# A change to a kernel

A Trainium2 kernel in Tile. Each change is traced through the code before it is run; then its result is given, and at the end why.

## The inputs

The reference program's inputs, by name, type and shape:

~~~text
x: float32 [2708, 128]
adj: float32 [2708, 2708]
L0_gnn_W: float32 [128, 128]
L0_gnn_b: float32 [128]
L1_gnn_Wq: float32 [1024, 128]
L1_gnn_Wk: float32 [1024, 128]
L1_gnn_Wv: float32 [1024, 128]
L1_gnn_Wo: float32 [128, 1024]
L2_gnn_W_n: float32 [128, 128]
L2_gnn_b_n: float32 [128]
L2_gnn_W_c: float32 [128, 128]
L2_gnn_b_c: float32 [128]
L2_gnn_gamma: float32 [128]
L2_gnn_beta: float32 [128]
L3_gnn_weight: float32 [128, 128]
L3_gnn_bias: float32 [128]
L3_gnn_w1: float32 [128, 256]
L3_gnn_b1: float32 [128]
~~~

## The kernel

This version passes the check below. Parts that the changes do not touch are left out, as marked.

~~~python
from contextlib import ExitStack
from itertools import chain
import concourse.bass as bass
import concourse.tile as tile
from concourse import mybir
from concourse.masks import make_identity
from concourse._compat import with_exitstack
FP = mybir.dt.float32
AF = mybir.ActivationFunctionType
ALU = mybir.AluOpType
AX = mybir.AxisListType
PSUM = bass.MemoryType.PSUM
DRAM = bass.MemoryType.DRAM
P = 128
BF = mybir.dt.bfloat16
BK = 512
HEAD = 8
GRP = 4
SLOT = 32
KS = 16
SEG = 5
CAND = 8 * SEG
ROOM = (16, 9, 8, 7, 7, 7, 6, 6, 6, 5, 5, 5, 5, 4, 4, 4, 4, 3, 3, 3, 2, 2)
STAY = 8
I32 = mybir.dt.int32
U32 = mybir.dt.uint32
MOST = 2.0**15
MAX_ADJ = 37
MAX_LOGIT = 0.225
C0, C1, C2, C3 = 0.99998689, 1.00002928, 0.502102, 0.16624528
F_ONE, B_ALL = 64, 5
LIN, XX, YY, XY, YYY, F_END = 1, 5, 15, 25, 41, 61
def _cuts(n, w):
    return [(s, min(w, n - s)) for s in range(0, n, w)]
# ... lines 35 to 57 left out
):
    nc = tc.nc
    N, C = x.shape
    assert C == P
    HD = wq.shape[0]
    assert HD == C * HEAD
    KC = HD // P
    NG = C // GRP
    rows = _cuts(N, P)
    NT = len(rows)
    NF = N // P
    REM = N - NF * P
    cols = _cuts(N, BK)
    NC = len(cols)
    assert NC <= 6
    assert NT == len(ROOM)
    EPS = 1e-5
    const = ctx.enter_context(tc.tile_pool(name="const", bufs=1))
    keep = ctx.enter_context(tc.tile_pool(name="keep", bufs=1))
    dram = ctx.enter_context(tc.tile_pool(name="dram", bufs=1, space=DRAM))
    ident = const.tile([P, P], FP, name="ident")
    make_identity(nc, ident)
    ones = const.tile([P, P], FP, name="ones")
    nc.gpsimd.memset(ones, 1.0)
    eps = const.tile([P, 1], FP, name="eps")
    nc.gpsimd.memset(eps, EPS)
    x_sb = keep.tile([P, NT, C], FP, name="x_sb")
    deg = keep.tile([P, NT], FP, name="deg")
    nc.gpsimd.memset(deg, 1.0)
    REC = 2 * KS + 1
    rec = keep.tile([P, NT, REC], I32, name="rec")
# ... lines 89 to 91 left out
    for t, (r0, _) in enumerate(rows):
        nc.gpsimd.iota(rec[:, t, 2 * KS :], pattern=[[0, 1]], base=r0, channel_multiplier=1)
    srt = keep.tile([P, NT, REC], I32, name="srt")
# ... lines 95 to 97 left out
    list_d = dram.tile([N, REC], I32, name="list_d")
    s_at = keep.tile([P, NT], I32, name="s_at")
    l_nbr = keep.tile([P, NT, KS], I32, name="l_nbr")
    l_val = keep.tile([P, NT, KS], FP, name="l_val")
    full = keep.tile([P, 1], FP, name="full")
    below = keep.tile([P, 2 * NT], FP, name="below")
    nc.gpsimd.memset(below, 0.0)
    ovf = keep.tile([1, 1], I32, name="ovf")
    few = keep.tile([P, 1], FP, name="few")
    flag = keep.tile([1, 2], I32, name="flag")
# ... lines 108 to 110 left out
    eighth = keep.tile([P, SEG], FP, name="eighth")
    nc.gpsimd.memset(eighth, 0.0)
    def neighbours(t, sz, a, pool, seg0, at48):
        cv = pool.tile([P, 2, CAND], FP, name="n_cv")
        ci = pool.tile([P, CAND], I32, name="n_ci")
# ... lines 116 to 122 left out
        pos = pool.tile([P, KS], I32, name="n_pos")
# ... lines 124 to 136 left out
        fl = pool.tile([P, CAND + KS], FP, name="n_fl")
# ... lines 138 to 141 left out
        hot = pool.tile([P, KS, CAND], FP, name="n_hot")
# ... lines 143 to 161 left out
        col = pool.tile([P, KS], FP, name="n_col")
        nc.vector.reduce_sum(col[:sz], hot[:sz, :, :SEG], axis=AX.X)
        nc.gpsimd.tensor_copy(nbr[:sz, t], col[:sz])
        yield
    def load_rows(eng, dst, src):
        if NF:
            eng.dma_start(dst[:, :NF], src[: NF * P].rearrange("(t p) c -> p t c", p=P))
        if REM:
            eng.dma_start(dst[:REM, NF], src[NF * P :])
    def store_rows(eng, dst, src):
        if NF:
            eng.dma_start(dst[: NF * P].rearrange("(t p) c -> p t c", p=P), src[:, :NF])
        if REM:
            eng.dma_start(dst[NF * P :], src[:REM, NF])
    load_rows(nc.sync, x_sb, x)
    pre = ExitStack()
    bp = pre.enter_context(tc.tile_pool(name="l01", bufs=1))
    hT = bp.tile([C, N], FP, name="hT")
    with ExitStack() as ph:
        lp = ph.enter_context(tc.tile_pool(name="l0", bufs=1))
        hp = ph.enter_context(tc.tile_pool(name="l0_h", bufs=3))
        np_ = ph.enter_context(tc.tile_pool(name="l0_n", bufs=2))
        ap = ph.enter_context(tc.tile_pool(name="l0_adj", bufs=4))
        tp = ph.enter_context(tc.tile_pool(name="l0_adjT", bufs=STAY))
        ps = ph.enter_context(tc.tile_pool(name="l0_ps", bufs=3, space=PSUM))
        pm = ph.enter_context(tc.tile_pool(name="l0_pm", bufs=2, space=PSUM))
        pa = ph.enter_context(tc.tile_pool(name="l0_pa", bufs=1, space=PSUM))
        def weight_turned(src, name):
            nat = ap.tile([P, KC, C], FP, name=f"{name}_nat", tag="a_nat")
            nc.sync.dma_start(nat, src.rearrange("(t p) c -> p t c", p=P))
            dst = bp.tile([P, HD], FP, name=name)
            for i0, iw in _cuts(KC, 4):
                pt = ps.tile([P, BK], FP, name="w_ps", tag="tr")
                for i in range(iw):
                    nc.tensor.transpose(pt[:, i * P : (i + 1) * P], nat[:, i0 + i], ident)
                nc.vector.tensor_copy(dst[:, i0 * P : (i0 + iw) * P], pt[:, : iw * P])
            return dst
        w0_sb = lp.tile([C, C], FP, name="w0_sb")
        nc.sync.dma_start(w0_sb, w0)
        b0_sb = lp.tile([P, C], FP, name="b0_sb")
        nc.sync.dma_start(b0_sb, b0.partition_broadcast(P))
        def rows_of_adj(t):
            r0, sz = rows[t]
            a = ap.tile([P, N], FP, name="a_nat", tag="a_nat")
            nc.sync.dma_start(a[:sz], adj[r0 : r0 + sz])
            return a
        def turned(t, a, both):
            sz = rows[t][1]
            at = tp.tile([P, NT, P], FP, name="a_tr")
            for m0, mw in _cuts(NT, 4):
                pt = ps.tile([P, 4, P], FP, name="a_ps", tag="tr")
# ... lines 213 to 224 left out
        dinv = lp.tile([P, NT], FP, name="dinv")
        fc = lp.tile([P, NT, C], FP, name="fc")
        junk = lp.tile([P, N], BF, name="junk")
        mv = lp.tile([P, NT, 2], FP, name="mv_0")
        nc.gpsimd.memset(mv, 1.0)
        with tc.manual_schedule():
# ... lines 231 to 235 left out
            for t, (_, sz) in enumerate(rows):
                st = hp.tile([P, nc.vector.BN_STATS_DIM], FP, name="ln_st")
                nc.vector.bn_stats(st[:sz], x_sb[:sz, t])
                nc.vector.bn_aggr(mv[:sz, t], st[:sz])
            rstd = lp.tile([P, NT], FP, name="rstd_0")
            nc.scalar.activation(rstd, mv[:, :, 1], AF.Sqrt, bias=eps)
            nc.vector.reciprocal(rstd, rstd)
            seg_i = lp.tile([P, SEG, 8], I32, name="seg_i")
            nc.gpsimd.iota(seg_i, pattern=[[seg_w, SEG], [0, 8]], base=0, channel_multiplier=0)
            seg0 = lp.tile([P, CAND], FP, name="seg0")
            nc.gpsimd.tensor_copy(seg0, seg_i.rearrange("p s e -> p (s e)"))
            at_i = lp.tile([P, CAND], I32, name="at_i")
            nc.gpsimd.iota(at_i, pattern=[[1, CAND]], base=0, channel_multiplier=0)
            at48 = lp.tile([P, CAND], FP, name="at48")
# ... lines 250 to 268 left out
            def normed_in(t0, tw):
                hg = hp.tile([P, 4, C], FP, name="h_1", bufs=2)
# ... lines 271 to 282 left out
                pt = ps.tile([P, BK], FP, name="ln_ps", tag="tr")
# ... lines 284 to 288 left out
                pf = ps.tile([P, 4, C], FP, name="fc_ps", tag="tr")
# ... lines 290 to 313 left out
            sums0 = [pa.tile([P, 4, C], FP, name=f"l0_s{g}") for g in range(-(-STAY // 4))]
# ... lines 315 to 363 left out
            rs1 = lp.tile([P, NT], FP, name="rs1")
            normed = []
            def normed_rows(t0, tw):
                hg = hp.tile([P, 4, C], FP, name="h_1", bufs=2)
                for t in range(t0, t0 + tw):
                    sz = rows[t][1]
                    st = hp.tile([P, nc.vector.BN_STATS_DIM], FP, name="ln_st")
# ... lines 371 to 387 left out
                pt = ps.tile([P, BK], FP, name="ln_ps", tag="tr")
# ... lines 389 to 396 left out
            def norm(n):
                for _ in range(n):
                    while normed and next(normed[0], "done") == "done":
                        normed.pop(0)
# ... lines 401 to 403 left out
            def product(t):
                sz = rows[t][1]
                at = there.pop(t)
                po = pm.tile([P, C], FP, name="l0_o", tag="mm")
                for m, (_, mz) in enumerate(rows):
                    nc.tensor.matmul(
                        po[:sz], at[:mz, m, :sz], fc[:mz, m], start=m == 0, stop=m == NT - 1
                    )
                return po
            def added(t, po):
                sz = rows[t][1]
                nc.vector.scalar_tensor_tensor(
                    x_sb[:sz, t], po[:sz], dinv[:sz, t : t + 1], x_sb[:sz, t],
                    ALU.mult, ALU.add,
                )
                if groups and sum(groups[0]) == t + 1:
                    normed.append(normed_rows(*groups.pop(0)))
            def positive(t):
                at = there.pop(t)
                for i, a in enumerate((at[:, :NF], at[:REM, NF:])):
                    n = a.shape[0]
                    nc.scalar.activation(
                        junk[:n, : a.shape[1] * P].rearrange("p (t c) -> p t c", c=P),
                        a, AF.Relu, scale=-1.0, accum_out=below[:n, 2 * t + i : 2 * t + i + 1],
                    )
            pos = {}
            positive(0)
            for t in range(STAY, NT):
# ... lines 432 to 434 left out
                sz = rows[t][1]
                if t not in early:
                    found.append([neighbours(t, sz, a, np_, seg0, at48), 0])
                    look(2)
# ... lines 439 to 458 left out
    di_d = dram.tile([N, 1], FP, name="di_d")
    di = keep.tile([P, NT, 1], FP, name="di")
# ... lines 461 to 464 left out
    VW = HEAD + 1
    QKV = 3 * HEAD + 1
    q_at, k_at, v_at = (slice(i * HEAD, (i + 1) * HEAD) for i in range(3))
    qkv_d = dram.tile([N * (P - 1) + NT * P, QKV], FP, name="qkv_d")
    o_d = dram.tile([N * P, HEAD], FP, name="o_d")
    q_n = dram.tile([NT * P, C, HEAD], FP, name="q_n")
    kv_n = dram.tile([NT * P, C, 2 * HEAD], FP, name="kv_n")
    more_n = dram.tile([NT * P, C, VW], FP, name="more_n")
    o_g = dram.tile([NG // 2, P, 2, GRP * NT * VW], FP, name="o_g")
    SHARED = 8
    WHOLE = N // NT
    LEFT = N - WHOLE * NT
    assert WHOLE < P and 0 < LEFT < NT
    USED = WHOLE + 1
    def load_group(eng, dst, g):
        for i in range(GRP):
            r0 = (g * GRP + i) * N
            eng.dma_start(
                dst[:, i].rearrange("p t k -> p (t k)"),
                qkv_d[r0 : r0 + P * NT].rearrange("(p t) k -> p (t k)", t=NT),
            )
    def store_heads(eng, h0, src):
        flat = o_d[h0 * N : (h0 + src.shape[1]) * N].rearrange("(i n) k -> i n k", n=N)
        even = WHOLE // 16 * 16
        for p0, p1, nt in ((0, even, NT), (even, WHOLE, NT), (WHOLE, WHOLE + 1, LEFT)):
            eng.dma_start(
                flat[:, p0 * NT : p0 * NT + (p1 - p0) * nt].rearrange(
                    "i (p t) k -> p i (t k)", t=nt
                ),
                src[p0:p1, :, :nt].rearrange("p i t k -> p i (t k)"),
            )
    def store_nodes(eng, dst, src):
        eng.dma_start(dst.rearrange("(p t) k -> p t k", t=NT), src)
    top = keep.tile([P, 4], FP, name="top")
    most2 = keep.tile([P, 2, C], FP, name="most2")
    x1_d = dram.tile([N, C], FP, name="x1_d")
    store_rows(nc.sync, x1_d, x_sb)
    def in_order(pool, ps):
        B = KS + 1
        cnt = pool.tile([P, NT], FP, name="s_cnt")
        on = pool.tile([P, NT, KS], FP, name="s_on")
        nc.vector.tensor_scalar(on, nval, 0.0, None, ALU.is_gt)
        nc.vector.reduce_sum(cnt, on, axis=AX.X)
        ki = pool.tile([P, B, NT], I32, name="s_ki")
        nc.gpsimd.iota(ki, pattern=[[-1, B], [0, NT]], base=KS, channel_multiplier=0)
        ui = pool.tile([P, P], I32, name="s_ui")
        nc.gpsimd.iota(ui, pattern=[[1, P]], base=0, channel_multiplier=-1)
        yield
        up = pool.tile([P, P], FP, name="s_up")
        nc.vector.tensor_copy(up, ui)
        nc.vector.tensor_scalar(up, up, 0.0, None, ALU.is_gt)
        is_in = pool.tile([P, B, NT], FP, name="s_in")
# ... lines 517 to 522 left out
        W = B * NT
        pt = ps.tile([P, BK], FP, name="s_tot", tag="tr")
        nc.tensor.matmul(pt[:, :W], ones, flat_in, start=True, stop=True)
        acc = [pool.tile([P, W], FP, name=f"s_acc{i}") for i in range(2)]
        nc.vector.memset(acc[0][:, :1], 0.0)
        nc.vector.tensor_copy(acc[0][:, 1:], pt[:, : W - 1])
        pt = ps.tile([P, BK], FP, name="s_pre", tag="tr")
        nc.tensor.matmul(pt[:, :W], up, flat_in, start=True, stop=True)
        pre = pool.tile([P, W], FP, name="s_before")
# ... lines 532 to 543 left out
        place = pool.tile([P, NT], FP, name="s_place")
# ... lines 545 to 548 left out
        yield
    def put_in_list(t):
        sz = rows[t][1]
        nc.gpsimd.indirect_dma_start(
            out=list_d,
            out_offset=bass.IndirectOffsetOnAxis(ap=s_at[:sz, t : t + 1], axis=0),
            in_=rec[:sz, t],
            in_offset=None,
        )
    W = keep.tile([P, B_ALL], FP, name="W")
    held = ctx.enter_context(tc.tile_pool(name="held", bufs=1, side="right"))
    fkp, fqp = ([held.tile([P, NT, 2, F_ONE], FP, name=f"f{e}{i}") for i in range(2)] for e in "kq")
    woT = held.tile([P, KC, C], FP, name="woT")
    wnT = held.tile([P, C], FP, name="wnT")
    wcT = held.tile([P, C], FP, name="wcT")
    w1T = held.tile([P, 2, C], FP, name="w1T")
    w3_sb = held.tile([C, C], FP, name="w3_sb")
    b3_sb = held.tile([1, C], FP, name="b3_sb")
    b1B = held.tile([P, C], FP, name="b1B")
    cb = held.tile([C, 4], FP, name="cb")
    bias, bc_sb, g_sb, be_sb = (cb[:, i : i + 1] for i in range(4))
    mv2 = held.tile([P, NT, 2], FP, name="mv2")
    nc.gpsimd.memset(mv2, 1.0)
    rs2 = held.tile([P, NT], FP, name="rs2")
    sh2 = held.tile([P, NT], FP, name="sh2")
    def late_weights(pool, psum):
        nat = pool.tile([P, 4, C], FP, name="l_nat")
# ... lines 576 to 581 left out
        wo_nat = pool.tile([P, HD], FP, name="wo_nat")
# ... lines 583 to 587 left out
        pt = psum.tile([P, 4, C], FP, name="l_tr", tag="mm")
# ... lines 589 to 595 left out
        for k0, kw in _cuts(KC, 4):
            pt = psum.tile([P, 4, C], FP, name="wo_tr", tag="mm")
# ... lines 598 to 601 left out
    def weights(pool, psum):
        r = pool.tile([1, 2, 2, F_ONE], FP, name="w_r")
        def put(row, v, o, n):
            nc.gpsimd.memset(r[:, row, :, o : o + n], v)
        def twos(row, v, o):
            put(row, 2.0 * v, o, 10)
            put(row, v, o + 3, 4)
# ... lines 609 to 632 left out
        pt = psum.tile([P, BK], FP, name="w_col", tag="mm")
# ... lines 634 to 645 left out
    early = att.enter_context(tc.tile_pool(name="early", bufs=1, side="right"))
    ps_m = att.enter_context(
        tc.tile_pool(name="l1_psm", bufs=1, space=PSUM, side="right")
    )
    D = C // 2
    NY = 2 * VW * B_ALL
    KV_BUFS = 2
    parts = [(0, NT // 2), (NT // 2, NT)]
    TM = max(b - a for a, b in parts)
    def features(mul, k, k2, f, most):
        T = k.shape[1]
        n = k.shape[0]
        gs = k[:, :, :HEAD].rearrange("p t (g e) -> p t g e", g=2)
        hs = k2[:, :, :HEAD].rearrange("p t (g e) -> p t g e", g=2)
        two = f[:, :, XX : XX + 20].rearrange("p t (g w) -> p t g w", g=2)
        yy = f[:, :, YY : YY + 10]
        def pair(e, o):
            w = 3 - e
            mul(
                two[..., o : o + w],
                gs[..., e : e + 1].to_broadcast([n, T, 2, w]),
                hs[..., e + 1 : 4],
            )
        def triple(o, left, right):
            w, v = left.shape[2], right.shape[2]
            if v == 1:
                mul(f[:, :, o : o + w], left, right.to_broadcast([n, T, w]))
            else:
                mul(
                    f[:, :, o : o + w * v].rearrange("p t (a b) -> p t a b", a=v),
                    left[:, :, None].to_broadcast([n, T, v, w]),
                    right[:, :, :, None].to_broadcast([n, T, v, w]),
                )
        def norms_of():
            n2 = early.tile([P, 2 * NT], FP, name="n2", bufs=2)
            nc.vector.tensor_reduce(n2, two[..., 3:7], axis=AX.XY, op=ALU.add)
            nc.vector.tensor_reduce(
                most, n2.rearrange("p (t i) -> p i t", i=2), axis=AX.X, op=ALU.max
            )
# ... lines 685 to 696 left out
    def prepare(g, got):
        raw = early.tile([P, GRP, NT, QKV], FP, name="raw", bufs=2)
        load_group(nc.sync, raw, g)
        for _ in range(4):
            yield
        got.append(raw)
        yield
    bqs = [early.tile([P, 2 * NT, 1 + HEAD], FP, name=f"bq{i}") for i in range(2)]
    for b in bqs:
        nc.gpsimd.memset(b, 1.0)
    wide = [early.tile([P, (TM - 1) * NY + P], FP, name=f"y{i}") for i in range(2)]
    mwp = [early.tile([P, P], FP, name=f"mw{i}") for i in range(2)]
    for b in wide + mwp:
        nc.gpsimd.memset(b, 0.0)
    def mul_v(o, x, y):
        nc.vector.tensor_tensor(o, x, y, ALU.mult)
    def mul_g(o, x, y):
        nc.gpsimd.tensor_tensor(o, x, y, ALU.mult)
    got = []
    orp = [early.tile([P, NT, GRP, VW], FP, name=f"o_raw{i}") for i in range(2)]
# ... lines 717 to 722 left out
    copied, turned_ = {}, {}
    def of_pair(d, at):
        i = 2 * (d % (GRP // 2))
        return got[d // (GRP // 2)][:, i : i + 2, :, at]
    def flat(a):
        return a.rearrange("p t i k -> p (t i) k")
    def copies(d, kq):
        nc.scalar.copy(kq[:, :, :, :HEAD].rearrange("p t i k -> p i t k"), of_pair(d, q_at))
        copied[d] = flat(kq)
    def keys(d):
        kv = early.tile([P, NT, 2, QKV - HEAD], FP, name="kv_t", bufs=KV_BUFS)
        nc.scalar.copy(kv.rearrange("p t i k -> p i t k"), of_pair(d, slice(HEAD, QKV)))
        turned_[d] = kv = flat(kv)
        fks[d] = fkp[d % 2]
        return features(mul_g, kv, kv, flat(fks[d]), most2[:, 1, 2 * d : 2 * d + 2])
    def with_values(d, h):
        t0, t1 = parts[h]
        T = 2 * (t1 - t0)
        kv = turned_[d][:, 2 * t0 : 2 * t1]
# ... lines 742 to 750 left out
    def queries(d):
        q = copied.pop(d)
        fqs[d] = fqp[d % 2]
        nc.scalar.copy(bqs[d % 2][:, :, 1:], q[:, :, :HEAD])
        return features(
            mul_v, q, bqs[d % 2][:, :, 1:], flat(fqs[d]), most2[:, 0, 2 * d : 2 * d + 2]
        )
    def moments(d, n0, n1):
        if d not in pms:
            pms[d] = ps_m.tile([P, BK], FP, name="m_ps")
# ... lines 761 to 770 left out
    def weighted(d):
        mws[d] = mwp[d % 2]
        m = pms.pop(d)
        n = VW * B_ALL
        for i in range(2):
            at = slice(i * F_ONE, i * F_ONE + F_END)
            nc.vector.tensor_tensor(
                mws[d][at, i * F_ONE : i * F_ONE + n].rearrange("p (k b) -> p k b", k=VW),
                m[at, i * n : i * n + n].rearrange("p (k b) -> p k b", k=VW),
                W[at, None].to_broadcast([F_END, VW, B_ALL]),
                ALU.mult,
            )
    FIRST = [(0, 4), (4, 8), (8, 11), (11, 17), (17, 22)]
    def opening():
# ... lines 785 to 791 left out
        def whole(part):
            for what in part.values():
                what()
                yield
        for _ in first:
# ... lines 797 to 801 left out
        copies(0, early.tile([P, NT, 2, QKV - HEAD], FP, name="kv_t", bufs=KV_BUFS))
        yield
        for _ in second:
# ... lines 805 to 814 left out
    with ExitStack() as ph:
        lp = ph.enter_context(tc.tile_pool(name="l1p", bufs=1))
        so = ph.enter_context(tc.tile_pool(name="l1p_so", bufs=1))
        op = ph.enter_context(tc.tile_pool(name="l1o", bufs=1))
        ps = ph.enter_context(tc.tile_pool(name="l1p_ps", bufs=1, space=PSUM))
        pm = ph.enter_context(tc.tile_pool(name="l1p_pm", bufs=6, space=PSUM))
        zero = lp.tile([NT * P - N, QKV], FP, name="zero")
        nc.gpsimd.memset(zero, 0.0)
        nc.sync.dma_start(qkv_d[N * P :], zero)
        HALF = C // 2
        with tc.manual_schedule():
            ots = [op.tile([P, C, QKV], FP, name=f"qkv{i}") for i in range(3)]
# ... lines 827 to 835 left out
            for t, (r0, sz) in enumerate(rows):
# ... lines 837 to 840 left out
                for i in range(3):
                    scale = (C**-0.5, 1.0, 1.0)[i]
                    for c0 in (0, HALF):
                        pq = pm.tile([P, BK], FP, name="qkv_ps", tag="mm")
# ... lines 845 to 868 left out
    held2 = ctx.enter_context(tc.tile_pool(name="held2", bufs=1, reuse_waits="tile"))
    nkv = [held2.tile([P, NT, C], FP, name=f"n_kv{i}") for i in range(2)]
# ... lines 871 to 874 left out
    def rows_of_adj2(i):
        t = in_turn[i]
        r0, sz = rows[t]
        natural[t] = four[i % 4]
        nc.sync.dma_start(natural[t][:sz], adj[r0 : r0 + sz])
    def measured(t):
        sz = rows[t][1]
        st = held2.tile([P, nc.vector.BN_STATS_DIM], FP, name="st2", bufs=3)
        nc.vector.bn_stats(st[:sz], x_sb[:sz, t])
        nc.vector.bn_aggr(mv2[:sz, t], st[:sz])
    def normed2(t0, t1):
# ... lines 886 to 891 left out
        for t in range(t0, t1):
# ... lines 893 to 897 left out
            yield
    def turned2(t0, t1, pt, copy):
        s0 = rows[t0][0]
        w = rows[t1 - 1][0] + rows[t1 - 1][1] - s0
        for t in range(t0, t1):
            sz = rows[t][1]
            o = (t - t0) * P
            nc.tensor.transpose(pt[:, o : o + sz], h2[:sz, t], ident[:sz, :sz])
        copy(hT2[:, s0 : s0 + w], pt[:, :w])
    turning, adding, known = [], [], []
    def project_out(both, turn_bank, sum_bank, woT, t):
        r0, sz = rows[t]
        nat, oT = both
        nc.sync.dma_start(
            nat[:sz], o_d[r0 * P : (r0 + sz) * P].rearrange("(p c) k -> p (c k)", c=P)
# ... lines 913 to 924 left out
        for j in range(KC // 4):
            nc.scalar.copy(
                oT[:, 4 * j : 4 * j + 4, :sz],
                pt[:, j].rearrange("p (k c) -> p k c", k=4)[:, :, :sz],
# ... lines 929 to 946 left out
    LOAD, SOON = 4, 1
    with ExitStack() as ph:
        lp = ph.enter_context(tc.tile_pool(name="l1_c", bufs=1, reuse_waits="tile"))
        big = ph.enter_context(tc.tile_pool(name="l1_big", bufs=5, reuse_waits="tile"))
        tm = ph.enter_context(tc.tile_pool(name="l1_tm", bufs=2, reuse_waits="tile"))
        sm = ph.enter_context(tc.tile_pool(name="l1_sm", bufs=2, reuse_waits="tile"))
        ftp = ph.enter_context(tc.tile_pool(name="l1_ft", bufs=2, reuse_waits="tile"))
        ps_t = ph.enter_context(tc.tile_pool(name="l1_pst", bufs=1, space=PSUM, reuse_waits="tile"))
        ps_g = ph.enter_context(tc.tile_pool(name="l1_psg", bufs=2, space=PSUM, reuse_waits="tile"))
        ps_v = ph.enter_context(tc.tile_pool(name="l1_psv", bufs=1, space=PSUM, reuse_waits="tile"))
        ps_q = ph.enter_context(tc.tile_pool(name="l1_psq", bufs=1, space=PSUM, reuse_waits="tile"))
        ps_c = ph.enter_context(tc.tile_pool(name="l1_psc", bufs=1, space=PSUM, reuse_waits="tile"))
        cw = s_val
        def sums(g, ro):
            nc.sync.dma_start(o_g[g // 2][:, g % 2], ro.rearrange("p t i k -> p (t i k)"))
        served = []
        def by_node():
            raws, loaded = {}, []
            def load():
                if own:
                    j = own.pop(0)
                    raws[j] = big.tile([P, GRP, NT, QKV], FP, name="n_raw", tag="big")
                    load_group(nc.sync, raws[j], j)
            own = list(range(SHARED, NG))
            todo = own[:]
            for _ in range(2):
                load()
                yield
            first, placed = 0, 0
            while todo or first < SHARED:
                pair = (first, first + 1)
                if first < SHARED and (not todo or len(got) == first + 2):
                    while len(got) < first + 2:
                        yield
                    first += 2
                else:
                    pair = (todo.pop(0), todo.pop(0))
                kv = nkv[pair[0] // 2 % 2].rearrange(
                    "p t (j i e k) -> p t j i e k", j=2, i=GRP, e=2
                )
                qn = big.tile([P, NT, 2, GRP, HEAD], FP, name="n_q", tag="big")
                for j in pair:
                    if j >= SHARED:
                        load()
                    raw = raws.pop(j) if j >= SHARED else got[j]
                    for dst, src in (
                        (kv[:, :, j % 2, :, 0], k_at),
                        (kv[:, :, j % 2, :, 1], v_at),
                        (qn[:, :, j % 2], q_at),
                    ):
                        nc.scalar.copy(dst, raw[:, :, :, src].rearrange("p i t k -> p t i k"))
                        yield
                        yield
                    if placed < NT:
                        put_in_list(placed)
                        placed += 1
                if pair[0] < SHARED:
                    served.append(pair)
                hs = slice(pair[0] * GRP, (pair[1] + 1) * GRP)
                store_nodes(
                    nc.sync,
                    kv_n[:, hs].rearrange("n i k -> n (i k)"),
                    kv.rearrange("p t j i e k -> p t (j i e k)"),
                )
                store_nodes(
                    nc.sync,
                    q_n[:, hs].rearrange("n i k -> n (i k)"),
                    qn.rearrange("p t j i k -> p t (j i k)"),
                )
            yield
        def sorted_rows():
            load_rows(nc.sync, srt, list_d)
            for _ in range(4):
                yield
            four_ = big.tile([P, 4, NT, KS], FP, name="s_four", tag="big")
            over, num, own_v, same = (four_[:, i] for i in range(4))
            nc.gpsimd.memset(over, 0.0)
            for t, room in enumerate(ROOM):
                c0 = min(room, KS - 1)
                nc.gpsimd.tensor_copy(over[:, t, c0:], s_val[:, t, c0:])
            yield
            own_n = sm.tile([P, NT, 1], FP, name="s_own", bufs=1)
            nc.gpsimd.tensor_copy(num, s_nbr)
            nc.gpsimd.tensor_copy(own_n, s_row)
            for _ in range(4):
                yield
            nc.vector.tensor_tensor(
                same, num, own_n.to_broadcast([P, NT, KS]), ALU.is_equal
            )
            nc.vector.tensor_scalar(l_val, s_val, 0.0, None, ALU.is_gt)
            nc.vector.tensor_tensor(same, same, l_val, ALU.mult)
            yield
            nc.vector.tensor_tensor(own_v, same, s_val, ALU.mult)
            nc.vector.tensor_tensor(l_val, s_val, own_v, ALU.subtract)
            nc.gpsimd.tensor_tensor(
                own_v[:, :, 1:],
                same[:, :, 1:],
                s_val[:, :, 0:1].to_broadcast([P, NT, KS - 1]),
                ALU.mult,
            )
            none = sm.tile([P, NT], FP, name="s_none", bufs=1)
            nc.vector.reduce_sum(none, same, axis=AX.X)
            nc.vector.tensor_scalar(none, none, 0.0, None, ALU.is_equal)
            nc.vector.tensor_tensor(over[:, :, 0], none, s_val[:, :, 0], ALU.mult)
            yield
            nc.gpsimd.tensor_tensor(
                l_val[:, :, 1:], l_val[:, :, 1:], own_v[:, :, 1:], ALU.add
            )
            nc.gpsimd.tensor_tensor(own_v, same, s_val, ALU.mult)
            nc.vector.reduce_sum(l_val[:, :, 0], own_v, axis=AX.X)
            yield
            nc.vector.tensor_tensor(
                own_v, num[:, :, 0:1].to_broadcast([P, NT, KS]), num, ALU.subtract
            )
            nc.vector.tensor_tensor(own_v, own_v, same, ALU.mult)
            yield
            nc.vector.tensor_tensor(num, num, own_v, ALU.add)
            nc.vector.tensor_scalar(num, num, 2.0, 1.0, ALU.mult, ALU.add)
            nc.vector.tensor_copy(l_nbr, num)
            yield
            nc.vector.tensor_reduce(
                full, over.rearrange("p t k -> p (t k)"), axis=AX.X, op=ALU.max
            )
            yield
        S = 1
        def from_neighbours():
# ... lines 1073 to 1078 left out
            c_two = ps_c.tile([P, 2, S, C], FP, name="c_c")
            done = []
            def load(b):
                t, s0, w = todo[b]
                r0, sz = rows[t]
                if s0 == 0:
                    qs[t] = tm.tile([P, C, HEAD], FP, name="c_q", tag="c_q")
                    nc.gpsimd.indirect_dma_start(
                        out=qs[t][:sz].rearrange("p c k -> p (c k)"),
                        out_offset=None,
                        in_=q_n.rearrange("n c k -> n (c k)"),
                        in_offset=bass.IndirectOffsetOnAxis(ap=s_row[:sz, t], axis=0),
                    )
                kvs[b] = big.tile([P, S, C, 2, HEAD], FP, name="c_kv", tag="big")
                for e in range(w):
                    nc.gpsimd.indirect_dma_start(
                        out=kvs[b][:sz, e].rearrange("p c e k -> p (c e k)"),
                        out_offset=None,
                        in_=kv_n.rearrange("n c k -> n (c k)"),
                        in_offset=bass.IndirectOffsetOnAxis(
                            ap=s_nbr[:sz, t, s0 + e : s0 + e + 1], axis=0
                        ),
                    )
            vs, ready = {}, []
            def logits(b):
                t, s0, w = todo[b]
                sz = rows[t][1]
                k = kvs[b][:sz, 0, :, 0]
                nc.gpsimd.tensor_tensor(k, k, qs[t][:sz], ALU.mult)
            def summed(b):
                t, s0, w = todo[b]
                sz = rows[t][1]
                cs[b] = c_two[:, b % 2, 0]
                nc.vector.reduce_sum(cs[b][:sz], kvs[b][:sz, 0, :, 0], axis=AX.X)
            def weigh(b):
                t, s0, w = todo[b]
                sz = rows[t][1]
                c = cs[b][:sz]
                nc.scalar.activation(c, c, AF.Exp)
                nc.scalar.activation(c, c, AF.Copy, scale=cw[:sz, t, s0 : s0 + 1])
                if s0 == 0:
                    dens[t] = sm.tile([P, C], FP, name="c_den")
                    nc.scalar.copy(dens[t][:sz], c)
            def values(b):
# ... lines 1123 to 1125 left out
                vs[b] = z = tm.tile([P, 2, BK // HEAD, HEAD], FP, name="c_v", tag="c_v")
# ... lines 1127 to 1135 left out
            def added(b):
# ... lines 1137 to 1139 left out
                if s0 == 0:
                    accs[t] = ps_v.tile([P, 2, BK], FP, name="v_ps")
# ... lines 1142 to 1164 left out
            def store():
                while ready:
                    t, acc = ready.pop()
                    sz = rows[t][1]
                    nc.gpsimd.indirect_dma_start(
                        out=more_n.rearrange("n c k -> n (c k)"),
                        out_offset=bass.IndirectOffsetOnAxis(ap=s_row[:sz, t], axis=0),
                        in_=acc[:sz].rearrange("p c k -> p (c k)"),
                        in_offset=None,
                    )
            load(0)
            if REM:
                none = tm.tile([P, C // 2 * VW], FP, name="none", tag="c_v")
# ... lines 1178 to 1185 left out
            M = len(todo)
# ... lines 1187 to 1210 left out
        def unit_of(g):
            return g // 2 if g < NG - 2 else g - NG // 2 + 1
        NU = unit_of(NG - 1) + 1
        def normalise(u):
# ... lines 1215 to 1218 left out
            if two:
                ro, co = (
                    big.tile([P, NT * nh * VW], FP, name=f"r_{e}", tag="big") for e in "oc"
                )
            else:
                both = big.tile([P, 2, NT * nh * VW], FP, name="r_both", tag="big")
# ... lines 1225 to 1243 left out
            rs = sm.tile([P, NT * GRP * 2], FP, name="r_rs")[:, : NT * nh]
# ... lines 1245 to 1259 left out
        def faster():
            pace[0] = 4.0
            yield
# ... lines 1263 to 1282 left out
        def normalising():
            while groups and all(t in known for t in range(*groups[0])):
                g = groups.pop(0)
                norms.append(normed2(*g))
                to_turn.append(g)
            if norms and next(norms[0], "done") == "done":
                norms.pop(0)
# ... lines 1290 to 1292 left out
        HOLD = 10**6
        def turn_bank():
            return ps_v.tile([P, 2, BK], FP, name="v_ps")
        def sum_bank():
            return ps_c.tile([P, 2, S, C], FP, name="c_c")[:, 0, 0]
        def projected(t, ring):
            nat, oT = (tm.tile([P, HD], FP, name="o_nat", tag=ring) for _ in range(2))
            both = nat, oT.rearrange("p (k c) -> p k c", k=KC)
            yield from project_out(both, turn_bank, sum_bank, woT, t)
# ... lines 1302 to 1320 left out
        def step(n, summed):
# ... lines 1322 to 1326 left out
            wait = next(entry[0], None)
            if wait is None:
                entry[3] = False
                under_way.remove(entry)
# ... lines 1331 to 1336 left out
        def run(gen):
            for _ in gen:
                pass
        chunks = [(0, 4), (4, 4), (8, 3), (11, 4), (15, 4), (19, 3)]
        assert sum(n for _, n in chunks) == NT
        NCH = len(chunks)
        def turn(d, c):
            t0, n = chunks[c]
            pt = ps_t.tile([P, 4, P], FP, name="f_ps", tag="tr")
            for m in range(n):
                nc.tensor.transpose(
                    pt[:, m, :USED], fqs[d][:USED, t0 + m].rearrange("p i f -> p (i f)"), ident[:USED, :USED]
                )
            fts[d, c] = ftp.tile([P, 4, P], FP, name="fT")
            nc.scalar.copy(fts[d, c][:, :n, :USED], pt[:, :n, :USED])
        def evaluate(d, c):
# ... lines 1353 to 1356 left out
            pg = ps_g.tile([P, 4, P], FP, name="g_ps")
# ... lines 1358 to 1366 left out
            z = tm.tile([P, 8, VW, B_ALL], FP, name="z")
# ... lines 1368 to 1381 left out
        def bounds():
# ... lines 1383 to 1386 left out
            low = sm.tile([P, 1], FP, name="low")
# ... lines 1388 to 1394 left out
            p2 = sm.tile([C, 2], FP, name="p2")
            for e in (1, 0):
                pt = ps_q.tile([P, NT, 2, HEAD + 1], FP, name="kq_ps").rearrange("p t i k -> p (t i k)")
# ... lines 1398 to 1402 left out
            pt = ps_q.tile([P, NT, 2, HEAD + 1], FP, name="kq_ps").rearrange("p t i k -> p (t i k)")
            nc.tensor.transpose(pt[:4, :P], top, ident)
            t4 = sm.tile([4, 1], FP, name="top4")
            nc.vector.tensor_reduce(t4, pt[:4, :P], axis=AX.X, op=ALU.max)
            yield
            pt = ps_q.tile([P, NT, 2, HEAD + 1], FP, name="kq_ps").rearrange("p t i k -> p (t i k)")
            nc.tensor.transpose(pt[:1, :4], t4, ident[:4, :4])
            bnd = sm.tile([1, 6], FP, name="bound")
# ... lines 1411 to 1423 left out
            pt = ps_q.tile([P, NT, 2, HEAD + 1], FP, name="kq_ps").rearrange("p t i k -> p (t i k)")
# ... lines 1425 to 1432 left out
        with tc.manual_schedule():
# ... lines 1434 to 1436 left out
            PG = GRP // 2
            turns_q = (("p0", "p1", "p2"), ("lin", "xy"), ("t0", "t1"), ("t2", "n"))
            turns_k = (("sq", "lin", "p0", "p1", "p2"), ("xy",), ("t0",), ("t1", "t2", "n"))
            for d in range(D):
                asked, keyed = {}, {}
                for c in range(NCH):
# ... lines 1443 to 1448 left out
                    if d + 1 < D and c == 0:
                        copies(d + 1, ps_q.tile([P, NT, 2, HEAD + 1], FP, name="kq_ps"))
# ... lines 1451 to 1500 left out
            while beside or under_way:
                if to_turn:
                    turned2(*to_turn.pop(0), ps_g.tile([P, BK], FP, name="g_ps"), copies_by[0])
# ... lines 1504 to 1508 left out
            for g in to_turn:
                turned2(*g, ps_g.tile([P, BK], FP, name="g_ps"), nc.scalar.copy)
    att.close()
    tab_d = dram.tile([N + 1, 4 * C], FP, name="tab_d")
    half_rows = tab_d.rearrange("n (e c) -> (n e) c", e=2)
    with ExitStack() as ph:
        with ExitStack() as gh:
            gp = gh.enter_context(tc.tile_pool(name="l1g", bufs=1))
            gw = gh.enter_context(tc.tile_pool(name="l1g_w", bufs=2))
            g_l = gh.enter_context(tc.tile_pool(name="l1g_l", bufs=1, space=PSUM))
            g_t = gh.enter_context(tc.tile_pool(name="l1g_t", bufs=1, space=PSUM))
            g_o = gh.enter_context(tc.tile_pool(name="l1g_o", bufs=1, space=PSUM))
            once = nc.values_load(flag[:, 0:1], min_val=0, max_val=1)
            with tc.For_i(0, once):
                with tc.For_i(0, C) as d:
                    nat = []
                    for at in (q_at, k_at, slice(2 * HEAD, QKV)):
                        a = gp.tile([P, NT, at.stop - at.start], FP, name=f"g_nat{len(nat)}")
# ... lines 1527 to 1529 left out
                    kT = gp.tile([HEAD, N], FP, name="g_kT")
                    for t, (r0, sz) in enumerate(rows):
                        pt = g_t.tile([P, BK], FP, name="g_tr", tag="tr")
                        nc.tensor.transpose(pt[:HEAD, :sz], k[:sz, t], ident[:sz, :sz])
                        nc.vector.tensor_copy(kT[:, r0 : r0 + sz], pt[:HEAD, :sz])
                    o = gp.tile([P, NT, HEAD], FP, name="g_o")
                    for t, (r0, sz) in enumerate(rows):
                        an = gw.tile([P, N], FP, name="g_adj")
                        nc.sync.dma_start(an[:sz], adj[r0 : r0 + sz])
                        pt = g_t.tile([P, BK], FP, name="g_tr", tag="tr")
                        nc.tensor.transpose(pt[:HEAD, :sz], q[:sz, t], ident[:sz, :sz])
                        qT = gw.tile([HEAD, P], FP, name="g_qT")
                        nc.vector.tensor_copy(qT[:, :sz], pt[:HEAD, :sz])
                        pl = g_l.tile([P, 2, BK], FP, name="g_l")
# ... lines 1544 to 1555 left out
                        mx = gw.tile([P, 1], FP, name="g_mx")
# ... lines 1557 to 1559 left out
                        po = g_o.tile([P, VW], FP, name="g_acc")
                        for m, (m0, mz) in enumerate(rows):
                            pt = g_t.tile([P, BK], FP, name="g_tr", tag="tr")
# ... lines 1563 to 1565 left out
                            pT = gw.tile([P, P], FP, name="g_pT")
# ... lines 1567 to 1570 left out
                        rs = gw.tile([P, 1], FP, name="g_rs")
# ... lines 1572 to 1575 left out
                for t in range(NT):
                    if t in final:
                        continue
                    both = (
                        gw.tile([P, HD], FP, name="g_on"),
                        gw.tile([P, KC, C], FP, name="g_oT"),
                    )
                    for _ in project_out(
                        both,
                        lambda: g_l.tile([P, 2, BK], FP, name="g_l"),
                        lambda: g_o.tile([P, C], FP, name="g_out", tag="g_acc"),
# ... lines 1587 to 1590 left out
                for t in range(0, final[0], 4):
# ... lines 1592 to 1594 left out
                    turned2(t, t1, g_t.tile([P, BK], FP, name="g_tr", tag="tr"), nc.scalar.copy)
        lp = ph.enter_context(tc.tile_pool(name="l2", bufs=1, reuse_waits="tile"))
        np_ = ph.enter_context(tc.tile_pool(name="l2_o", bufs=1, reuse_waits="tile"))
        ps = ph.enter_context(
            tc.tile_pool(name="l2_ps", bufs=2, space=PSUM, reuse_waits="tile")
        )
        def last_rows():
            nats = []
            for t in final:
                r0, sz = rows[t]
                nat = np_.tile([P, HD], FP, name=f"o_nat{t}")
# ... lines 1606 to 1610 left out
            for t, nat in zip(final, nats):
                sz = rows[t][1]
                oT = np_.tile([P, KC, C], FP, name=f"o_T{t}")
                for j in range(0, KC, 4):
                    pt = ps.tile([P, 4, P], FP, name="o_tr", tag="tr")
# ... lines 1616 to 1621 left out
                po = ps.tile([P, BK], FP, name="o_ps", tag="tr")
# ... lines 1623 to 1630 left out
            turned2(final[0], NT, ps.tile([P, BK], FP, name="ln_ps", tag="tr"), nc.vector.tensor_copy)
        diB = lp.tile([P, N], FP, name="diB")
        ag = lp.tile([C, N], FP, name="ag")
        y = lp.tile([C, N], FP, name="y2")
        st = lp.tile([C, NC, nc.vector.BN_STATS_DIM], FP, name="bn_st")
        with tc.tile_pool(name="l2_pa", bufs=1, space=PSUM) as pa, tc.manual_schedule():
            pgs = [pa.tile([C, BK], FP, name=f"pg{c}") for c in range(NC)]
# ... lines 1638 to 1673 left out
        mv = lp.tile([C, 2], FP, name="bn_mv")
        nc.vector.bn_aggr(mv, st.rearrange("p c k -> p (c k)"))
        rstd = lp.tile([C, 1], FP, name="bn_rstd")
        nc.scalar.activation(rstd, mv[:, 1:2], AF.Sqrt, bias=eps)
        nc.vector.reciprocal(rstd, rstd)
        shift = lp.tile([C, 1], FP, name="shift")
# ... lines 1680 to 1682 left out
        with tc.tile_pool(name="l3_g4", bufs=NC) as g4, tc.tile_pool(
            name="l3_ln", bufs=2, space=PSUM
        ) as p_ln, tc.tile_pool(name="l3_ab", bufs=2, space=PSUM) as p_ab, tc.manual_schedule():
            z1 = g4.tile([1, 4 * C], FP, name="tab_z", bufs=1)
            nc.vector.memset(z1, 0.0)
            nc.sync.dma_start(tab_d[N : N + 1], z1)
            mvs = [g4.tile([P, 4, 2], FP, name="mv3") for _ in range(NC)]
            for m in mvs:
                nc.gpsimd.memset(m, 1.0)
            def column(c):
# ... lines 1693 to 1702 left out
                pt = ps.tile([P, 4, C], FP, name="y_tr", tag="tr")
# ... lines 1704 to 1708 left out
                tab = g4.tile([P, 4, 4, C], FP, name="tab4")
                for a, b, sz in parts:
                    nc.vector.tensor_tensor(xg[:sz, a:b], xg[:sz, a:b], pt[:sz, a:b], ALU.add)
                st3 = g4.tile([P, 4, nc.vector.BN_STATS_DIM], FP, name="st3")
# ... lines 1713 to 1718 left out
                rs3 = g4.tile([P, 4], FP, name="rs3")
# ... lines 1720 to 1732 left out
                pt = p_ln.tile([P, BK], FP, name="ln_ps", tag="tr")
# ... lines 1734 to 1737 left out
                hT3 = g4.tile([C, BK], FP, name="hT3", bufs=3)
                nc.scalar.copy(hT3[:, :cw], pt[:, :cw])
                yield
                pw = p_ab.tile([P, 4, 2, C], FP, name="ab_ps")
# ... lines 1742 to 1768 left out
            while going or todo:
                if todo:
                    going.append(column(todo.pop(0)))
                going = [g for g in going if next(g, "done") != "done"]
    def gather(dst, src, idx):
        nc.gpsimd.indirect_dma_start(
            out=dst,
            out_offset=None,
            in_=src,
            in_offset=bass.IndirectOffsetOnAxis(ap=idx, axis=0),
        )
    def gating(pool, g, own, sz, k):
        z = pool.tile([P, KS, C], FP, name="z")[:, :k]
        nc.vector.tensor_tensor(
            z[:sz], g[:sz, :, :C], own[:sz, None].to_broadcast([sz, k, C]), ALU.add
        )
        nc.scalar.activation(z[:sz], z[:sz], AF.Sigmoid)
        return z
    def weighing(pool, g, z, sz, val, k):
        c = pool.tile([P, KS], FP, name="c")[:, :k]
        nc.vector.reduce_sum(c[:sz], z[:sz], axis=AX.X)
        nc.vector.tensor_tensor(c[:sz], c[:sz], val[:sz], ALU.mult)
        nc.vector.tensor_tensor(
            z[:sz], g[:sz, :, C:], c[:sz, :, None].to_broadcast([sz, k, C]), ALU.mult
        )
        return z
    nc.vector.tensor_scalar_mul(l_val, l_val, few)
    with ExitStack() as ph, tc.manual_schedule():
        gp = ph.enter_context(tc.tile_pool(name="l3_g", bufs=4, reuse_waits="tile"))
        zp = ph.enter_context(tc.tile_pool(name="l3_z", bufs=2, reuse_waits="tile"))
        sm = ph.enter_context(tc.tile_pool(name="l3_sm", bufs=3))
        op = ph.enter_context(tc.tile_pool(name="l3_o", bufs=6))
        ps = ph.enter_context(tc.tile_pool(name="l3_ps", bufs=3, space=PSUM))
        pm = ph.enter_context(tc.tile_pool(name="l3_pm", bufs=3, space=PSUM))
        gs, zs, ots = {}, {}, {}
        def gathers(t):
            sz, k = rows[t][1], ROOM[t]
            gs[t] = g = gp.tile([P, KS + 1, 2 * C], FP, name="g")
            gather(g[:sz, :2].rearrange("p e c -> p (e c)"), tab_d, s_row[:sz, t])
            for i in range(1, k):
                gather(g[:sz, i + 1], half_rows, l_nbr[:sz, t, i : i + 1])
        def weighed(t):
            sz, k = rows[t][1], ROOM[t]
            g = gs[t]
            z = gating(zp, g[:, 1 : k + 1], g[:, 0, C:], sz, k)
            yield
            zs[t] = weighing(zp, g[:, 1 : k + 1], z, sz, l_val[:, t, :k], k)
            yield
        def projected(t):
            sz, k = rows[t][1], ROOM[t]
            z = zs.pop(t)
            pu = ps.tile([C, P], FP, name="sup_ps")
# ... lines 1821 to 1825 left out
            su = sm.tile([C, P], FP, name="sup")
            nc.scalar.copy(su[:, :sz], pu[:, :sz])
            po = pm.tile([P, C], FP, name="l3_o")
# ... lines 1829 to 1831 left out
            ots[t] = ot = op.tile([P, C], FP, name="o3")
            nc.vector.tensor_tensor(ot[:sz], gs.pop(t)[:sz, 0, :C], po[:sz], ALU.add)
            yield
        def scatter(t):
            sz = rows[t][1]
            nc.gpsimd.indirect_dma_start(
                out=out,
                out_offset=bass.IndirectOffsetOnAxis(ap=s_row[:sz, t], axis=0),
                in_=ots.pop(t)[:sz],
                in_offset=None,
            )
# ... lines 1843 to 1851 left out
    with tc.tile_pool(name="l3_more", bufs=2) as mp, tc.tile_pool(
        name="l3_once", bufs=1
    ) as m1, tc.tile_pool(name="l3_mps", bufs=1, space=PSUM) as ps:
        revj = m1.tile([P, N], FP, name="revj")
        last = m1.tile([P, NT], FP, name="last")
        count = m1.tile([P, NT], FP, name="count")
        adj_flat = adj.rearrange("n m -> (n m)").rearrange("(e o) -> e o", o=1)
        more = m1.tile([P, NT, C], FP, name="more")
        bn = m1.tile([P, NT, C], FP, name="bn")
        with tc.For_i(0, nc.values_load(ovf, min_val=0, max_val=1)):
# ... lines 1862 to 1866 left out
            ri = mp.tile([P, N], I32, name="key")
            nc.gpsimd.iota(ri, pattern=[[-1, N]], base=N, channel_multiplier=0)
            nc.vector.tensor_copy(revj, ri)
            for t, (r0, sz) in enumerate(rows):
                key = mp.tile([P, N], FP, name="key")
# ... lines 1872 to 1874 left out
            most = mp.tile([P, 1], FP, name="most")
            nc.vector.tensor_reduce(most, count, axis=AX.X, op=ALU.max)
            pt = ps.tile([P, BK], FP, name="most_ps", tag="most_ps")
            nc.tensor.transpose(pt[:1, :P], most, ident)
            n_f = mp.tile([1, 1], FP, name="n_f")
            nc.vector.tensor_reduce(n_f, pt[:1, :P], axis=AX.X, op=ALU.max)
            nc.vector.tensor_scalar_add(n_f, n_f, 7.0)
            n_i = mp.tile([1, 1], I32, name="n_i")
# ... lines 1883 to 1885 left out
            with tc.For_i(0, rounds):
                for t, (r0, sz) in enumerate(rows):
                    key = mp.tile([P, N], FP, name="key")
# ... lines 1889 to 1895 left out
                    m = mp.tile([P, 8], FP, name="key_m")
                    nc.vector.max(m[:sz], key[:sz])
                    nc.vector.tensor_copy(last[:sz, t : t + 1], m[:sz, 7:8])
                    f = mp.tile([P, 8], FP, name="col_f")
                    idx = mp.tile([P, 8], I32, name="idx")
                    ent = mp.tile([P, 8], I32, name="ent")
                    val = mp.tile([P, 8], FP, name="val")
                    nc.vector.tensor_scalar(f[:sz], m[:sz], -1.0, float(N), ALU.mult, ALU.add)
                    nc.vector.tensor_scalar(idx[:sz], f[:sz], 2.0, 1.0, ALU.mult, ALU.add)
                    row = mp.tile([P, 1], I32, name="row_i")
                    nc.gpsimd.iota(row, pattern=[[0, 1]], base=r0, channel_multiplier=1)
                    base = mp.tile([P, 1], FP, name="row_f")
# ... lines 1908 to 1922 left out
                    g = mp.tile([P, 8, 2 * C], FP, name="g")
# ... lines 1924 to 1926 left out
                    e = mp.tile([P, C], FP, name="extra")
# ... lines 1928 to 1931 left out
            for t, (r0, sz) in enumerate(rows):
                pt = ps.tile([P, BK], FP, name="more_ps", tag="most_ps")
                nc.tensor.transpose(pt[:, :sz], more[:sz, t], ident[:sz, :sz])
                mT = mp.tile([C, P], FP, name="more_T")
                nc.vector.tensor_copy(mT[:, :sz], pt[:, :sz])
                pt = ps.tile([P, BK], FP, name="more_ps", tag="most_ps")
# ... lines 1938 to 1940 left out
_INS = [
# ... lines 1942 to 1945 left out
def kernel(**inputs):
# ... lines 1947 to 1953 left out
    for name in _INS:
        a = _np.ascontiguousarray(inputs[name])
        arrays[f"in_{name}_dram"] = a
        args.append(
            nc.dram_tensor(
# ... lines 1959 to 1961 left out
    args.append(
        nc.dram_tensor("out_0_dram", inputs["x"].shape, FP, kind="ExternalOutput").ap()
# ... lines 1964 to 1969 left out
~~~

## The check

Each version is built for the chip and then run in the instruction-level simulator with its race detector on. The run must end, and the outputs must be finite and agree with the reference within bounds. A version can fail by a data race, a semaphore race, a deadlock, NaN or inf, wrong values, a read of memory that it has not written, or a refusal by the build. The simulator fills memory that was never written with NaN and refuses most reads of bytes that still belong to an earlier tile. Tile gives a tile its slot at its first write; tiles of one tag take their slots in the order in which the code first writes them, while other ready work may be reordered; a deadlock over slots is found when the kernel is built. The race detector takes semaphore waits and drains, with what follows from them, as order. Queue order serves between TensorE's matmuls and transposes, except in the row-tile case below; on another engine it does not order a compute instruction's write after an earlier compute instruction's read, whatever the distance. It also counts as data races, when nothing orders them, two engines on one PSUM bank and 32-partition quadrant, reads included; two matmuls from different row tiles of one tiling mode into one bank and quadrant; and two Pool instructions in which different Q7 cores both read or both write the same 16 partitions, the cores being counted from each operand's start partition. A wait on an engine's compute instruction covers its earlier compute instructions. Most reads of SBUF or PSUM bytes last written under another tensor's name are refused, padding included.

## Change 1, to the kernel above

~~~diff
--- before.py
+++ after.py
@@ -471,7 +471,7 @@
     kv_n = dram.tile([NT * P, C, 2 * HEAD], FP, name="kv_n")
     more_n = dram.tile([NT * P, C, VW], FP, name="more_n")
     o_g = dram.tile([NG // 2, P, 2, GRP * NT * VW], FP, name="o_g")
-    SHARED = 8
+    SHARED = 10
     WHOLE = N // NT
     LEFT = N - WHOLE * NT
     assert WHOLE < P and 0 < LEFT < NT
@@ -969,7 +969,7 @@
                     load_group(nc.sync, raws[j], j)
             own = list(range(SHARED, NG))
             todo = own[:]
-            for _ in range(2):
+            for _ in range(3):
                 load()
                 yield
             first, placed = 0, 0
@@ -985,21 +985,20 @@
                     "p t (j i e k) -> p t j i e k", j=2, i=GRP, e=2
                 )
                 qn = big.tile([P, NT, 2, GRP, HEAD], FP, name="n_q", tag="big")
-                for j in pair:
-                    if j >= SHARED:
-                        load()
-                    raw = raws.pop(j) if j >= SHARED else got[j]
-                    for dst, src in (
-                        (kv[:, :, j % 2, :, 0], k_at),
-                        (kv[:, :, j % 2, :, 1], v_at),
-                        (qn[:, :, j % 2], q_at),
-                    ):
-                        nc.scalar.copy(dst, raw[:, :, :, src].rearrange("p i t k -> p t i k"))
+                if pair[0] >= SHARED:
+                    load()
+                    load()
+                both = [raws.pop(j) if j >= SHARED else got[j] for j in pair]
+                for dst, at in ((qn, q_at), (kv[:, :, :, :, 0], k_at), (kv[:, :, :, :, 1], v_at)):
+                    for j, raw in enumerate(both):
+                        nc.scalar.copy(
+                            dst[:, :, j], raw[:, :, :, at].rearrange("p i t k -> p t i k")
+                        )
                         yield
+                        if placed < NT and not placed > pair[1]:
+                            put_in_list(placed)
+                            placed += 1
                         yield
-                    if placed < NT:
-                        put_in_list(placed)
-                        placed += 1
                 if pair[0] < SHARED:
                     served.append(pair)
                 hs = slice(pair[0] * GRP, (pair[1] + 1) * GRP)
~~~

### Trace

1. The diff, hunk by hunk.
 - Hunk 1: `SHARED = 8` becomes 10. It touches `own`, `todo`, the bound on `first`, the indices into `got` and `served`.
 - Hunk 2: the opening `load()` calls go from 2 to 3. It touches tag "big" of pool `l1_big` (`n_raw` tiles) and the sync DMA queue.
 - Hunk 3: the per-group `load()` becomes two calls ahead of the copies of an own pair. Both raws are taken at once into `both`. The copies run q, k, v over both groups, so `qn` is now written first. `put_in_list` moves between the yields, with the guard `not placed > pair[1]`. It touches tag "big", the `kv` and `qn` views, the ScalarE queue and the Pool queue.

2. Hunk 1, the indices. `NG = C // GRP` is 128 // 4 = 32. `own = list(range(SHARED, NG))` gives 10..31, which is 22 groups or 11 pairs. The shared pairs are (0,1) to (8,9), five of them. Pair (8,9) is taken when `len(got) == first + 2`, or, with `todo` empty, after `while len(got) < first + 2`. `got` grows by `got.append(raw)` in `prepare`, and `raw` has `bufs=2` in `early`. How `served` gates the next `prepare` lies in lines that are left out, so nothing is concluded about that pacing. Parity holds: 10 is even, so no pair straddles the boundary, and `first += 2` ends at 10.

3. Hunk 3, the shapes. `kv` is viewed as `p t j i e k`. Then `kv[:, :, :, :, 0]` has axes p t j i k, and `dst[:, :, j]` leaves p t i k. For q, `qn` is `[P, NT, 2, GRP, HEAD]`, and `qn[:, :, j]` is also p t i k. The source `raw[:, :, :, at]` is p i t k, rearranged to p t i k. All sides agree at [128, 22, 4, 8]. The old index `j % 2` equals the new `enumerate` index because `pair[0]` is even. ScalarE reads and writes SBUF, which is legal. The name `at` is local to `by_node` and hides nothing used later in the printed part of that function.

4. Hunk 3, the list. Does `placed` reach 22? Each pair offers six chances. With own pairs alone, pair (10,11) gives 6, (12,13) gives 12, (14,15) stops at 16 because of the guard, (16,17) gives 18, (18,19) gives 20 and (20,21) gives 22. So the whole list is issued before `by_node` ends, and `load_rows(nc.sync, srt, list_d)` in `sorted_rows` follows as a tracked dependency. An interleaved shared pair, such as (0,1), adds only up to `placed` of 2, which does not lower the end count. This closes on `if placed < NT and not placed > pair[1]`.

5. Are the raws present when popped? The opening loads give 10, 11, 12. Pair (10,11) adds 13 and 14, then pops 10 and 11. Pair (12,13) adds 15 and 16 and pops 12 and 13. At the last pair, (30,31), `if own` makes the calls idle and both were loaded long before. No KeyError arises.

6. The slots of tag "big". The pool is `tile_pool(name="l1_big", bufs=5, ...)`, and both `n_raw` and `n_q` carry `tag="big"`. A tile gets its slot at its first write: for `n_raw` that is the `load_group` DMA, for `qn` the first `nc.scalar.copy` into it. The version before the change, first own pair (8,9): the opening writes 8 and 9 (2 slots); `load()` writes 10 (3); the k and v copies of group 8 go to `kv`, then the q copy gives `qn` a slot (4); `load()` writes 11 (5). Group 8 has been read for the last time by then, so 12 has a slot to wait for. Five slots are enough there.

7. The changed version, first own pair (10,11), with no shared pair before it. The opening three calls write `n_raw` 10, 11, 12 (slots 0, 1, 2). Next, `if pair[0] >= SHARED: load() load()` writes 13 and 14 (slots 3, 4). All five slots are held and nothing has been read yet. Then the first copy is `nc.scalar.copy(dst[:, :, j], ...)` with `dst = qn`, j = 0, source raw 10. It is the first write of `qn`, the sixth tile of the tag. Which slot can it have?
 - Raw 10 is released after its q, k and v copies. Its q copy is this very instruction, and the k and v copies come later in code.
 - Raw 11 is released after its three copies, the q one writing the same `qn`.
 - Raws 12, 13 and 14 are read only by pairs (12,13) and (14,15), later still on ScalarE.
 So `qn` waits for a slot that is freed only after `qn` has been written.

8. Does a shared pair taken first avoid it? Suppose `len(got) == 2` at that moment, so pair (0,1) comes first. Live: 10, 11, 12, and the `qn` of that pair in slot 3. Shared pairs make no `load()`, as the condition on `pair[0]` shows, and their raws lie in `early`. That `qn` is released after its `store_nodes` to `q_n`. Then the first own pair writes 13 into slot 4 and 14 into a slot that may wait for that store. Afterwards 10..14 occupy all five slots, and the next `qn` again has none. Further shared pairs first only repeat this, since `todo` still begins with (10,11).

9. Could ordering freedom break the cycle? Tiles of one tag are first written in code order, so 13 and 14 come before `qn`; moreover, the part that drives these generators stands under `tc.manual_schedule()`. Letting the k and v copies go first would not help, because the q copy of raw 10 must still write `qn` before raw 10 is free. `reuse_waits="tile"` appears on the pool; whatever its detail, a slot cannot be handed over while its data still has pending readers.

10. Verdict. Shapes, indices, the list and the raw lookups hold. The tag "big" needs six live tiles (five raws and one `qn`) with five slots, on every order of pairs. A data race or stale read would need the kernel to get past this point. The forecast is a slot deadlock found at build, at the first `qn` write of pair (10,11).

Verdict before the run: it deadlocks (chance of passing: 3 in 100).

### Result

The version deadlocked.

~~~text
DeadlockException: Deadlock detected!
Tile f_ps_3873 (needed by I-3874, InstMatmult from kernel.py::1346) is waiting for a slot of tag 'tr' of pool 'l1_pst' (bufs=1); all of that tag's slots are held by f_ps_3834.
Tile n_q_3819 (needed by I-3830, InstTensorCopy from kernel.py::994) is waiting for a slot of tag 'big' of pool 'l1_big' (bufs=5); all of that tag's slots are held by n_raw_3568, n_raw_3601, n_raw_3606, n_raw_3820, n_raw_3825.
If the tiles on a line above must be live at the same time, raise bufs= for their tag or give some of them another tag.
  line 1964, in kernel: with _tile.TileContext(nc) as tc:
~~~

## Trying a fix

Step 7 found it: `n_q_3819` needs a slot at I-3830, while `n_raw_3568`, `n_raw_3601`, `n_raw_3606`, `n_raw_3820` and `n_raw_3825` hold all five. `f_ps_3873` is likely stuck behind that ScalarE copy. Loading after the copies frees two raws first, keeping the three opening loads and `bufs=5`.

~~~diff
--- before.py
+++ after.py
@@ -986,7 +986,4 @@
                 )
                 qn = big.tile([P, NT, 2, GRP, HEAD], FP, name="n_q", tag="big")
-                if pair[0] >= SHARED:
-                    load()
-                    load()
                 both = [raws.pop(j) if j >= SHARED else got[j] for j in pair]
                 for dst, at in ((qn, q_at), (kv[:, :, :, :, 0], k_at), (kv[:, :, :, :, 1], v_at)):
@@ -1002,4 +999,7 @@
                 if pair[0] < SHARED:
                     served.append(pair)
+                else:
+                    load()
+                    load()
                 hs = slice(pair[0] * GRP, (pair[1] + 1) * GRP)
                 store_nodes(
~~~

At the first own pair, raws 10, 11, 12 and `qn` hold four slots; 13 takes the fifth and 14 the slot of 10 after its copies. Later pairs again start with at most three raws, one `qn` and at most one older `qn` whose store is already written. Every popped raw is loaded. SBUF space is unchanged. The risk lies in left-out pacing of `got` with `SHARED = 10`, and in other "big" tiles interleaved there. Chance of passing: 77 in 100.

The patched version passed the check.

The run confirms that `SHARED = 10`, three opening loads and five slots pass with both loads after the copies; it was not run on a chip. The patch cures the fault. It gives up having two more groups requested before the pair's copies: three raws are then present, not five. `for _ in range(2)` with the early loads would also count 2 + 2 + 1 = 5.

## Why change 1 failed

Tile gives a slot at the first write, as the check's description says, so creating `qn` ahead of the loads reserves nothing. Before the change only three raws were written ahead of the first write of `qn`, and the pair's second `load()` came after all three copies of its first group. At the first own pair, with no shared pair before it, four slots served at that write, and the fifth was free for the next load; at a later pair an older `qn` may hold the fifth until its store, which comes earlier in the code, is done.

On a chip. The build stops while the instructions are being ordered, so no program exists and nothing reaches a chip.

The trace in hindsight. The forecast was right, and step 7 decided it, with five raws before the first write of `qn`, "the sixth tile of the tag".

Step 5 is false in "both were loaded long before": with three opening loads and two per own pair, group 30 comes in at pair (26,27) and group 31 only at (28,29), the pair directly before. Its conclusion about the lookups stands.

Step 2 left the `served` pacing open, on left-out lines, and step 9 left `reuse_waits="tile"` open. Neither mattered to this stop. The trace did not foresee the `f_ps` wait. The patched version keeps `SHARED = 10` and the list placement of step 4, and passed with both.

To carry over. When loads are moved ahead of the first write of another tile with the same tag, count the tiles live at that first write against `bufs`, and check whether any holder can be freed without that write.
